# A change to a kernel

A Trainium2 kernel in raw Bass. Each change is traced through the code before it is run; then its result is given, and at the end why.

## The inputs

The reference program's inputs, by name, type and shape:

~~~text
L0_attn_a_x: float32 [4, 512, 256]
L0_attn_a_log_decay: float32 [16]
L0_attn_a_Wq: float32 [256, 256]
L0_attn_a_Wk: float32 [256, 256]
L0_attn_a_Wv: float32 [256, 256]
L0_attn_a_Wo: float32 [256, 256]
L0_attn_a_Wg1: float32 [256, 16]
L0_attn_a_Wg2: float32 [16, 256]
L0_attn_a_norm_w: float32 [256]
L0_attn_b_Wq: float32 [256, 256]
L0_attn_b_Wk: float32 [256, 64]
L0_attn_b_Wv: float32 [256, 64]
L0_attn_b_Wout: float32 [256, 256]
L0_ffn_gate_weight: float32 [32, 256]
L0_ffn_gate_up_proj: float32 [32, 192, 256]
L0_ffn_down_proj: float32 [32, 256, 96]
~~~

## The kernel

This version passes the check below. Parts that the changes do not touch are left out, as marked.

~~~python
from contextlib import ExitStack, contextmanager
import concourse.bass as bass
import numpy as np
from concourse import mybir
F32 = mybir.dt.float32
F32R = mybir.dt.float32r
I32 = mybir.dt.int32
U32 = mybir.dt.uint32
ALU = mybir.AluOpType
ACT = mybir.ActivationFunctionType
AX = mybir.AxisListType
P = 128
B, N, D = 4, 512, 256
TT = N // P
NT = B * TT
KD = D // P
H, HD = 16, 16
KV = 4
G = H // KV
PAD = 32
E, TOPK, KEEP = 32, 8, 0.8
INTER = 96
QKV = D + 2 * KV * HD
ROW = D + 2 * E
# ... lines 25 to 29 left out
STORED = DUMMY + E * P
PARTS_AT = 212960
# ... lines 32 to 37 left out
AREA = 4 * TT * H * HD + TT * QKV + 3 * 4 * TT * KV * HD
# ... lines 39 to 42 left out
    def sem(name):
        given.append(nc.alloc_semaphore(name))
        return given[-1]
# ... lines 46 to 48 left out
class Area:
    def __init__(self, nc, ctx, name, columns):
        ctx.enter_context(nc.sbuf_tensor(name, [P, columns], F32))
        self.nc, self.name, self.end = nc, name, nc.sbuf_base
        self.start = self.end - 4 * columns
class Placer:
    def __init__(self, area, use):
        self.area, self.use, self.at = area, use, area.start
    def take(self, name, shape, dt):
        size = int(np.prod(shape[1:])) * 4
        v = self.area.nc.alloc_sbuf_tensor_at(f"{self.use}_{name}", shape, dt, offset=self.at)
        self.at += (size + 31) // 32 * 32
        assert self.at <= self.area.end
        return v
def loaded_parts(nc, ctx, name, shape):
    hi = ctx.enter_context(nc.sbuf_tensor(f"{name}_hi", shape, F32R))
    area = Area(nc, ctx, f"{name}_area", int(np.prod(shape[1:])))
    return Parts(hi, Placer(area, name).take("lo", shape, F32R)), Placer(area, name).take("raw", shape, F32)
class Steps:
    def __init__(self, eng, sem, base=0):
        self.eng, self.sem, self.base, self.n = eng, sem, base, 0
# ... lines 70 to 74 left out
class Parts:
    def __init__(self, hi, lo):
        self.hi, self.lo = hi, lo
    def __getitem__(self, i):
        return Parts(self.hi[i], self.lo[i])
def product(nc, out, stationary, moving, start, stop):
    pairs = [(s, m, sp, mp) for s, m in zip(stationary, moving) for sp, mp in PASSES]
    for i, (s, m, sp, mp) in enumerate(pairs):
        last = nc.tensor.matmul(out, s.hi if sp == "hi" else s.lo, m.hi if mp == "hi" else m.lo,
# ... lines 84 to 90 stand in the diff
    HT2 = TT // 2
    W = HT2 * P
# ... lines 93 to 99 stand in the diff
            return ctx.enter_context(nc.sbuf_tensor(f"a_{n}", shape, dt))
        def sem(n):
            return signal(f"a_{n}")
        def parts(n, shape):
            return Parts(sb(n + "_hi", shape, F32R), sb(n + "_lo", shape, F32R))
# ... lines 105 to 110 left out
        norm_w = sb("norm_w", [P, D])
        ld_heads = sb("ld_heads", [P, H])
        ld_rows = sb("ld_rows", [P, KD])
        gap = sb("gap", [P, P])
# ... lines 115 to 121 stand in the diff
        k_decay = sb("k_decay", [P, H])
# ... lines 123 to 129 stand in the diff
        v_pad = sb("v_pad", [P, TT, H, PAD])
        g1 = sb("g1", [P, W])
# ... lines 132 to 138 stand in the diff
        o_t = sb("o_t", [P, 2, N])
        og = sb("og", [P, 2, D])
        sq = sb("sq", [P, D])
        ss = sb("ss", [P, H])
# ... lines 143 to 146 left out
        og_t = parts("og_t", [P, KD, P])
        norm = Norm(nc, sb, signal, "a_ln", xn, HT2)
        vec = sem("vec")
        early_loaded, const_loaded, late_loaded = sem("early_loaded"), sem("const_loaded"), sem("late_loaded")
        w_hi_done, w_lo_done = sem("w_hi_done"), sem("w_lo_done")
        k_left_done, decay_raw, decay_done = sem("k_left_done"), sem("decay_raw"), sem("decay_done")
        v_zero, root_set = sem("v_zero"), sem("root_set")
        q_ready, q_sb, k_ready, k_sb = sem("q_ready"), sem("q_sb"), sem("k_ready"), sem("k_sb")
# ... lines 155 to 163 stand in the diff
        scaled, normed = sem("scaled"), sem("normed")
        og_turned, og_hi, og_lo = sem("og_turned"), sem("og_hi"), sem("og_lo")
        y_ready, y_added = sem("y_ready"), sem("y_added")
        bank_front, banks_route, bank_y, bank_turned = 0, [ps[:, 1, :]] * 4, 2, 3
        bank_s, bank_o, bank_kv = 4, 6, 7
        ident_loaded = sem("ident_loaded")
        early = [(w_qkv, w_qkv_raw, d["Wqkv"]), (w_g1, w_g1_raw, d["Wg1"])]
# ... lines 171 to 177 stand in the diff
        def exists(chunk):
            return not isinstance(chunk, int) or 0 <= chunk < NT
        def first(b):
            return isinstance(b, int) and b == 0
        def last(b):
            return isinstance(b, int) and b == B - 1
        def batches(body):
            for b in range(B):
                body(b)
        def steps_at(unit):
            for f in range(B - 1):
                step = unit - (f + 1) * UNITS - FINAL
                if 0 <= step < routing.STEPS:
                    yield step, f
        def scatters_at(unit):
            for f in range(B - 1):
                at = 2 * (unit - (f + 1) * UNITS - FINAL - routing.PLACED)
# ... lines 195 to 197 left out
        def next_half(u, b):
            nth = u // STEPS_AHEAD + 1
            return 2 * b + nth, nth % 2
        def front_of(s, g):
            if isinstance(g, int) and g == 0:
                return ps[:, (bank_front, bank_y, bank_turned)[(s - 1) % 3], :]
            return ps[:, bank_front, :]
        def is_next(u, b):
            return not (last(b) and u >= STEPS_AHEAD)
        def x_half(g, h, b):
            return X[:, bass.ds(b * TT + h * HT2, HT2), :]
        def split_loaded(eng, loads, loaded):
            eng.wait_ge(loaded, 16 * len(loads))
            for w, raw, _ in loads:
# ... lines 212 to 218 left out
        def _(sp):
            first_loads(sp, 0)
            sp.dma_start(ident[:, :], d["ident"]).then_inc(ident_loaded, 16)
            for _, raw, src in early:
                sp.dma_start(raw[:, :, :], src.rearrange("p (k n) -> p k n", k=KD)).then_inc(early_loaded, 16)
            for dst, src in consts:
                sp.dma_start(dst[:, :], src).then_inc(const_loaded, 16)
# ... lines 226 to 231 stand in the diff
                x = [xt[:, k, :] for k in range(KD)]
                front, alone = front_of(s, g), isinstance(g, int) and g == 0
                if s == 1:
                    if some(g):
                        pe.wait_ge(kv_sb, HT2 * g)
                    for k in range(KD):
                        norm.turn(pe, g, k, ident, front[:, k * W:(k + 1) * W])
                if s in (2, 3):
# ... lines 240 to 242 left out
                    elif not alone:
                        pe.wait_ge(q_sb, g + 1)
# ... lines 245 to 254 left out
                if s in (5, 7):
                    t = (s - 5) // 2
                    if alone:
                        pe.wait_ge(q_sb if t == 0 else g1_sb, 1)
                    else:
                        pe.wait_ge(g1_sb if t == 0 else gate_sb, g + 1)
                    product(nc, front, [xt[:, k, t * P:(t + 1) * P] for k in range(KD)],
                            [w_qkv[:, k, D:3 * D] for k in range(KD)], True, True).then_inc(kv_ready, 1)
                if s == 6:
# ... lines 264 to 266 left out
                    else:
                        pe.wait_ge(kv_sb, HT2 * g + 1)
                    for t in range(HT2):
                        ins = nc.tensor.matmul(front[:, t * D:(t + 1) * D], g1[:, t * P:(t + 1) * P], w_g2[:, :],
                                               start=True, stop=True)
# ... lines 272 to 287 stand in the diff
                if some((TT - 1) * b + n):
                    pe.wait_ge(outer_masked, (TT - 1) * b + n)
                for m in range(KD):
                    ins = nc.tensor.matmul(ps[:, bank_kv, m * HH * PAD:(m + 1) * HH * PAD],
                                           k_dec[:, n % 2, m * P:(m + 1) * P],
                                           v_pad[:, n, m * HH:(m + 1) * HH, :], start=True, stop=True)
                ins.then_inc(outer_ready, 1)
            def output(i, b):
                n, q = i // QUADS, i % QUADS
                c = TT * b + n
                if q == 0:
                    pe.wait_ge(kv_sb, c + 1)
# ... lines 300 to 305 left out
                    if n >= 1:
                        pe.wait_ge(dec_ready, 2 * (c + 1))
# ... lines 308 to 312 left out
                pe.wait_ge(weight_ready, UNITS * b + i + 1)
# ... lines 314 to 358 left out
            def route(unit):
                for step, f in steps_at(unit):
                    if (step, f) == (0, 0):
                        pe.wait_ge(tables_loaded, 16 * routing.TABLES)
                    routing.tensor(pe, step, f, banks_route)
            pe.wait_ge(ident_loaded, 16)
            for s in range(STEPS_AHEAD):
                if s == 6:
                    pe.wait_ge(const_loaded, 16 * len(consts))
                project(s, 0)
            batches(body)
            output(UNITS - 1, B - 1)
            for u in range(UNITS, UNITS + DRAIN):
                finish(u // QUADS, u % QUADS, B - 1)
                route(UNITS * (B - 1) + u)
        @block.scalar
        def _(act):
            def project(s, g, h):
                front, cols = front_of(s, g), slice(h * W, (h + 1) * W)
                if s == 1:
                    act.wait_ge(norm.turned, KD * (g + 1))
                    nc.scalar.copy(xt.hi[:, :, :],
# ... lines 381 to 388 stand in the diff
                                         ACT.Silu).then_inc(k_sb, 1)
                if s == 4:
                    act.wait_ge(g1_ready, g + 1)
                    nc.scalar.copy(g1[:, :], front[:, 0:W]).then_inc(g1_sb, 1)
                if s in (5, 7):
                    t = (s - 5) // 2
                    act.wait_ge(kv_ready, HT2 * g + t + 1)
                    nc.scalar.activation(k_tok[:, HT2 * h + t, :], front[:, 0:D], ACT.Silu)
                    nc.scalar.activation(v_pad[:, HT2 * h + t, :, 0:HD],
                                         front[:, D:2 * D].rearrange("p (h e) -> p h e", e=HD),
                                         ACT.Silu).then_inc(kv_sb, 1)
                if s == 6:
                    act.wait_ge(gate_ready, g + 1)
                    nc.scalar.activation(gate[:, HT2 * h:HT2 * (h + 1), :],
                                         front.rearrange("p (t n) -> p t n", t=HT2),
                                         ACT.Sigmoid).then_inc(gate_sb, 1)
            def finish(n, q, b):
                c = TT * b + n
                if q == 0 and exists(c - 1):
                    act.wait_ge(o_ready, c)
                    if some(c - 2):
                        act.wait_ge(o_turned, c - 2)
                    nc.scalar.copy(o_t[:, (n - 1) % 2, :], ps[:, bank_o, :]).then_inc(o_sb, 1)
                if q == 3 and exists(c - 2):
                    act.wait_ge(og_turned, c - 1)
                    if some(c - 2):
# ... lines 415 to 434 stand in the diff
                        project(u % STEPS_AHEAD, g, h)
                    route(UNITS * b + u)
            def route(unit):
                for step, f in steps_at(unit):
                    routing.scalar(act, step, f, banks_route)
            split_loaded(act, early, early_loaded)
            for s in range(STEPS_AHEAD):
                project(s, 0, 0)
                if s == 1:
                    act.wait_ge(const_loaded, 16 * len(consts))
                    for h in range(H):
                        ins = nc.scalar.activation(decay[:, h, :], gap[:, :], ACT.Exp, scale=ld_heads[:, h:h + 1])
                    ins.then_inc(decay_raw, 1)
                    for m in range(KD):
                        nc.scalar.activation(q_decay[:, m, :], ahead[:, :], ACT.Exp, scale=ld_rows[:, m:m + 1])
                    act.wait_ge(k_left_done, 1)
                    nc.scalar.activation(k_decay[:, :], k_left[:, :], ACT.Exp)
                    nc.scalar.activation(chunk_decay[:, :], ld_rows[:, :], ACT.Exp,
                                         scale=float(P)).then_inc(decay_raw, 1)
                    act.wait_ge(v_zero, 1)
            split_loaded(act, late, late_loaded)
            batches(body)
            for u in range(UNITS, UNITS + DRAIN):
                finish(u // QUADS, u % QUADS, B - 1)
# ... lines 459 to 475 stand in the diff
                    heads = slice(q * HH, (q + 1) * HH)
                    pool.wait_ge(ms_ready, c - 1)
                    if some(c - 2):
# ... lines 479 to 481 left out
                if q == 2 and exists(c - 1):
                    pool.wait_ge(og_ready, c)
                    if some(c - 1):
                        pool.wait_ge(ss_ready, c - 1)
                    nc.gpsimd.tensor_tensor(sq[:, :], og[:, (n - 1) % 2, :], og[:, (n - 1) % 2, :],
# ... lines 487 to 496 stand in the diff
                    route(UNITS * b + u)
            def route(unit):
                for step, f in steps_at(unit):
                    routing.gpsimd(pool, step, f)
                for f, k in scatters_at(unit):
                    routing.scatter(pool, f, k, xs_dram)
            norm.exponent(pool)
            routing.exponent(pool)
            nc.gpsimd.memset(root[:, :], -0.5).then_inc(root_set, 1)
# ... lines 506 to 513 stand in the diff
                route(UNITS * (B - 1) + u)
        @block.vector
        def _(dve):
            def statistics(g, h, b):
# ... lines 518 to 520 left out
            def project(s, g, h, b):
                if s == 0:
                    norm.scale(dve, g, x_half(g, h, b))
                if s == 1:
                    dve.wait_ge(norm.hi_ready, KD * (g + 1))
                    nc.vector.tensor_tensor(xt.lo[:, :, :], front_of(s, g).rearrange("p (k n) -> p k n", k=KD),
                                            xt.hi[:, :, :].bitcast(F32), ALU.subtract).then_inc(norm.lo_ready, KD)
            def decayed(n, b):
                c = TT * b + n
                dve.wait_ge(kv_sb, c + 1)
                dve.wait_ge(q_sb, 2 * b + n // HT2 + 1)
                if some(c - 1):
                    dve.wait_ge(o_ready, c - 1)
                nc.vector.tensor_tensor(k_dec[:, n % 2, :].rearrange("p (h e) -> p h e", e=HD),
                                        k_tok[:, n, :].rearrange("p (h e) -> p h e", e=HD),
                                        k_decay[:, :, None].broadcast_to([P, H, HD]),
                                        ALU.mult).then_inc(dec_ready, 1)
                nc.vector.tensor_tensor(q_dec[:, n % 2, :, :], q_t[:, :, n * P:(n + 1) * P], q_decay[:, :, :],
                                        ALU.mult).then_inc(dec_ready, 1)
# ... lines 540 to 548 stand in the diff
                    dve.wait_ge(o_ready, TT * b)
                    dve.wait_ge(state_ready, (TT - 2) * b)
                if n >= 1 and some((TT - 2) * b + n - 1):
                    dve.wait_ge(state_ready, (TT - 2) * b + n - 1)
                dst = state[:, 1, :, :] if n == 0 else outer[:, :, :]
                ins = nc.vector.tensor_tensor(dst, ps[:, bank_kv, :].rearrange("p (m c) -> p m c", m=KD),
                                              diagonal[:, None, :].broadcast_to([P, KD, HH * PAD]), ALU.mult)
# ... lines 556 to 566 left out
            def finish(n, q, b):
# ... lines 568 to 576 left out
                if q == 1 and exists(c - 1):
                    dve.wait_ge(o_turned, c)
                    dve.wait_ge(gate_sb, 2 * b + (n - 1) // HT2 + 1)
                    if some(c - 2):
                        dve.wait_ge(normed, c - 2)
                    src = ps[:, bank_turned, :].rearrange("p (h e) -> p h e", e=PAD)[:, :, 0:HD]
                    nc.vector.tensor_tensor(og[:, (n - 1) % 2, :].rearrange("p (h e) -> p h e", e=HD), src,
                                            gate[:, (n - 1) % TT, :].rearrange("p (h e) -> p h e", e=HD),
                                            ALU.mult).then_inc(og_ready, 1)
                if q == 2 and exists(c - 2):
                    rows = og[:, n % 2, :].rearrange("p (h e) -> p h e", e=HD)
                    dve.wait_ge(rrms_ready, 2 * (c - 1))
                    nc.vector.tensor_tensor(rows, rows, rrms[:, :, None].broadcast_to([P, H, HD]),
                                            ALU.mult).then_inc(scaled, 1)
# ... lines 591 to 593 left out
                    nc.vector.tensor_tensor(og_norm[:, :], og[:, n % 2, :], norm_w[:, :], ALU.mult).then_inc(normed, 1)
                if q == 3 and exists(c - 1):
                    dve.wait_ge(sq_ready, c)
                    nc.vector.tensor_reduce(ss[:, :], sq[:, :].rearrange("p (h e) -> p h e", e=HD),
                                            AX.X, ALU.add).then_inc(ss_ready, 1)
# ... lines 599 to 601 left out
                    nc.vector.tensor_scalar(ms[:, :], ss[:, :], 1.0 / HD, 1e-5, ALU.mult, ALU.add).then_inc(ms_ready, 1)
            def route(unit):
                for step, f in steps_at(unit):
                    if step == 0:
                        dve.wait_ge(y_added, TT * (f + 1))
                    if (step, f) == (0, 0):
                        dve.wait_ge(tables_loaded, 16 * routing.TABLES)
                    routing.vector(dve, step, f, banks_route)
            def body(b):
                for u in range(UNITS):
# ... lines 612 to 623 left out
                    if u % STEPS_AHEAD == STEPS_AHEAD - 1 and not last(b):
                        if first(b) and u < STEPS_AHEAD:
                            dve.wait_ge(x_loaded[1], 16)
# ... lines 627 to 631 left out
            dve.wait_ge(x_loaded[0], 16)
# ... lines 633 to 637 left out
            dve.wait_ge(const_loaded, 16 * len(consts))
            nc.vector.tensor_scalar(k_left[:, :], ld_heads[:, :], left[:, 0:1], None,
                                    ALU.mult).then_inc(k_left_done, 1)
            dve.wait_ge(decay_raw, 2)
            nc.vector.tensor_tensor(decay[:, :, :], decay[:, :, :], causal[:, None, :].broadcast_to([P, H, P]),
                                    ALU.mult).then_inc(decay_done, 1)
# ... lines 644 to 649 left out
class Norm:
    def __init__(self, nc, take, signal, name, xn, tiles=TT):
        def sb(n, shape):
            return take(f"{name}_{n}", shape, F32)
        def sem(n):
            return signal(f"{name}_{n}")
# ... lines 656 to 685 left out
    def scale(self, eng, f, x):
# ... lines 687 to 689 left out
        for t in range(self.tiles):
            self.nc.vector.tensor_scalar(self.xn[:, t, :], x[:, t, :], self.mean_var[:, t, 0:1],
                                         self.rstd[:, t:t + 1], ALU.subtract, ALU.mult).then_inc(self.xn_ready, 1)
# ... lines 693 to 698 left out
    def high(self, eng, f, k, xt, bank):
        eng.wait_ge(self.turned, KD * f + k + 1)
        self.nc.scalar.copy(xt.hi[:, k, :], bank[:, 0:self.tiles * P]).then_inc(self.hi_ready, 1)
# ... lines 702 to 723 left out
class Routing:
    STEPS = 15
    PLACED = 13
    RINGS = 2
    ALL = TT * TOPK
    def __init__(self, nc, take, signal, name, X, ident, tables, rows, xt, tab, pads, index):
        def sb(n, shape, dt=F32):
            return take(f"{name}_{n}", shape, dt)
        def sem(n):
            return signal(f"{name}_{n}")
        self.nc, self.X, self.ident, self.tables = nc, X, ident, tables
        self.rows, self.xt, self.tab, self.pads, self.index = rows, xt, tab, pads, index
# ... lines 736 to 764 left out
        self.before = sb("before", [P, TT + 1, E])
# ... lines 766 to 794 left out
        self.scattered = [sem(f"scattered{f}") for f in range(B)]
# ... lines 796 to 822 left out
        nc, ps = self.nc, banks
# ... lines 824 to 851 left out
    def scalar(self, act, step, f, banks):
        nc = self.nc
        if step in (4, 5):
            k = step - 4
            act.wait_ge(self.turned, KD * f + k + 1)
            nc.scalar.copy(self.xt[:, k, :], banks[k]).then_inc(self.xt_ready, 1)
# ... lines 858 to 860 left out
    def vector(self, dve, step, f, banks):
# ... lines 862 to 875 left out
        if step == 2:
# ... lines 877 to 879 left out
            rows = self.x_rows(f)
            for t in range(TT):
                nc.vector.tensor_scalar(rows[:, t, 0:D], self.X[:, f * TT + t, :], self.mean_var[:, t, 0:1],
                                        self.rstd[:, t:t + 1], ALU.subtract, ALU.mult).then_inc(self.xn_ready, 1)
# ... lines 884 to 902 left out
        if step == 8:
# ... lines 904 to 907 left out
            src = tables.carry[:, :] if f == 0 else self.before[:, TT, :]
# ... lines 909 to 977 left out
        for n, (after, tiles) in enumerate(PHASES):
# ... lines 979 to 1071 left out
class Results:
    RING = 2
    FOLDS = TOPK.bit_length() - 1
    def __init__(self, nc, sem, X, ys, slots, parts, y_dram):
        self.nc, self.X, self.ys, self.slots, self.parts, self.y_dram = nc, X, ys, slots, parts, y_dram
# ... lines 1077 to 1087 left out
    def scatter(self, pool, u):
        i = self.at(u)
        for j in range(2):
            self.nc.gpsimd.indirect_dma_start(
                self.y_dram, bass.IndirectOffsetOnAxis(self.slots[:, i, j:j + 1].bitcast(U32), 0), self.ys[:, i, j, :],
                None, bounds_check=NT * P * TOPK - 1, oob_is_err=False).then_inc(self.scattered[i], 16)
    def load(self, sp, t):
        if t >= self.RING:
            sp.wait_ge(self.added, t - self.RING + 1)
        rows = self.y_dram[t * P * TOPK:(t + 1) * P * TOPK, :].rearrange("(p r) n -> p r n", r=TOPK)
        sp.dma_start(self.parts[:, t % self.RING, :, :], rows).then_inc(self.loaded[t % self.RING], 16)
    def add(self, dve, t):
        dve.wait_ge(self.loaded[t % self.RING], 16 * (t // self.RING + 1))
        parts, left = self.parts[:, t % self.RING, :, :], TOPK
# ... lines 1102 to 1106 left out
        self.nc.vector.tensor_tensor(self.X[:, t, :], self.X[:, t, :], parts[:, 0, :], ALU.add).then_inc(self.added, 1)
def experts(nc, ident, ps, name, routing, w_gu, w_d, xs_dram, results, steps_at, scatters_at, results_at, loads_at,
            adds_at, out_rows, wait_weights):
    RING = 8
    PAIRS = TILES // 2
    LAST = len(PHASES) - 1
    GU = 2 * INTER
# ... lines 1114 to 1117 left out
    with ExitStack() as ctx:
        signal = ctx.enter_context(signals(nc))
        def sb(n, shape, dt=F32):
            return ctx.enter_context(nc.sbuf_tensor(f"{name}_{n}", shape, dt))
        def sem(n):
            return signal(f"{name}_{n}")
# ... lines 1124 to 1148 left out
        def _(sp):
            def load(i):
# ... lines 1151 to 1163 left out
                sp.dma_start(xs[:, u % RING, j, :], xs_dram[bass.ds(row, P), :]).then_inc(loaded[u % RING], 16)
# ... lines 1165 to 1179 left out
            def store(t):
                sp.wait_ge(results.added, t + 1)
                sp.dma_start(out_rows[:, t, :], results.X[:, t, :]).then_inc(out_stored, 16)
# ... lines 1183 to 1191 left out
            if out_rows is not None:
                for t in range(NT - results.RING, NT):
                    store(t)
                sp.wait_ge(out_stored, 16 * NT)
# ... lines 1196 to 1249 left out
        def _(act):
# ... lines 1251 to 1255 left out
            def silu(u):
# ... lines 1257 to 1259 left out
                src = ps[:, bank_gu[u % 2], 0:2 * GU].rearrange("p (j n) -> p j n", j=2)[:, :, 0:INTER]
                nc.scalar.activation(gate[:, u % 2, :, :], src, ACT.Silu).then_inc(silu_done, 1)
# ... lines 1262 to 1276 left out
        def _(dve):
            def gated(u):
# ... lines 1279 to 1284 left out
                nc.vector.tensor_tensor(h[:, u % 2, :, 0:INTER], up, gate[:, u % 2, :, :],
                                        ALU.mult).then_inc(h_ready, 1)
# ... lines 1287 to 1321 left out
def attention(nc, X, ident, ps, d, area, routing, xs_dram, results, load_down):
    PAIRS = H // 2
    SRC = 4 * HD
    GROUP = TT * 2
    UNITS = KV * GROUP
    ROT = D + KV * HD
    HEADS = H + KV
    LAG = 2
    RING = LAG + 1
    LATE = 6
    with ExitStack() as ctx:
        signal = ctx.enter_context(signals(nc))
        def sb(n, shape, dt=F32):
            return ctx.enter_context(nc.sbuf_tensor(f"b_{n}", shape, dt))
        def sem(n):
            return signal(f"b_{n}")
# ... lines 1338 to 1343 left out
        xt = Parts(sb("xt_hi", [P, KD, N], F32R), sb("xt_lo", [P, KD, N], F32R))
# ... lines 1345 to 1354 left out
        q_t = sb("q_t", [P, PAIRS, N], F32R)
        k_t = sb("k_t", [P, 2 * KV, N], F32R)
# ... lines 1357 to 1367 left out
        vec, const_loaded, zeroed, root_set = sem("vec"), sem("const_loaded"), sem("zeroed"), sem("root_set")
# ... lines 1369 to 1387 left out
        consts = [(w_out_raw[:, :, :].rearrange("p k n -> p (k n)"), d["Wout"]),
# ... lines 1389 to 1398 left out
        def last(b):
            return isinstance(b, int) and b == B - 1
# ... lines 1401 to 1442 left out
        def _(sp):
            sp.dma_start(w_qkv_raw[:, :], d["WqkvB"]).then_inc(w_loaded, 16)
            for dst, src in consts:
                sp.dma_start(dst, src).then_inc(const_loaded, 16)
# ... lines 1447 to 1450 left out
            sp.wait_ge(q_turned, PAIRS * B)
            sp.wait_ge(k_turned, PAIRS * B)
            sp.wait_ge(v_copied, KV * B)
            load_down(sp)
        @block.tensor
        def _(pe):
# ... lines 1457 to 1474 left out
            def turn(f, i):
# ... lines 1476 to 1487 left out
                for t in range(TT):
                    rows = q_stack[:, t * H + 2 * i:t * H + 2 * i + 2, :].rearrange("p r c -> p (r c)")
# ... lines 1490 to 1492 left out
                for t in range(TT):
                    src = k_stack[:, t * KV + g, (1 - low) * SRC:(1 - low) * SRC + P]
# ... lines 1495 to 1534 left out
            def turn_heads(y, b):
                if y == 0:
                    pe.wait_ge(head_ready, KV * (b + 1))
                if last(b):
                    pe.wait_ge(exp_done, UNITS * B)
# ... lines 1540 to 1566 left out
            def body(b, more):
                for u in range(UNITS):
# ... lines 1569 to 1581 left out
                    for step, f in steps_at(u, b):
                        if step == 4:
                            pe.wait_ge(qkv_sb, TT * min(b + 2, B))
# ... lines 1585 to 1597 left out
        def _(act):
# ... lines 1599 to 1619 left out
            def q_out(f, i):
                act.wait_ge(q_turned, PAIRS * f + i + 1)
                nc.scalar.copy(q_t[:, i, :], ps[:, turn_bank(f, i), :]).then_inc(q_parts, 1)
# ... lines 1623 to 1630 left out
            def body(b, more):
                for u in range(UNITS):
# ... lines 1633 to 1646 left out
                    nc.scalar.activation(probs[:, u % RING, :, :], ps[:, 2 * (u % 2):2 * (u % 2) + 2, :], ACT.Exp,
                                         scale=float(HD) ** -0.5).then_inc(exp_done, 1)
# ... lines 1649 to 1652 left out
            act.wait_ge(const_loaded, 16 * len(consts))
# ... lines 1654 to 1662 left out
        def _(pool):
            def prepare(slot, f):
                if slot == 1 and not first(f):
                    norm.invert(pool, f)
                if 11 <= slot < 11 + TT:
                    t = slot - 11
                    pool.wait_ge(qkv_sb, TT * f + t + 1)
                    nc.gpsimd.tensor_tensor(squares[:, t, :], raw[:, t, 0:ROT], raw[:, t, 0:ROT],
                                            ALU.mult).then_inc(squares_done, 1)
# ... lines 1672 to 1700 left out
        def _(dve):
            half = HD // 2
            def rotate(t, f, steps):
                def table(v, o, n):
                    return v[:, t, None, o:o + n].broadcast_to([P, HEADS, n])
                rows, cos_term, sin_term = (v[:, t, 0:ROT].rearrange("p (h e) -> p h e", e=HD)
                                            for v in (raw, term1, term2))
                if first(f) and t == 0:
                    dve.wait_ge(const_loaded, 16 * len(consts))
# ... lines 1710 to 1718 left out
            def prepare(slot, f, done):
# ... lines 1720 to 1744 left out
                if slot == 17:
                    dve.wait_ge(rrms_ready, f + 1)
                    nc.vector.tensor_tensor(raw_q, raw_q, rrms[:, 0, :, None].broadcast_to([P, TT, D]), ALU.mult)
                    nc.vector.tensor_tensor(raw_k, raw_k, rrms[:, 1, :, None].broadcast_to([P, TT, KV * HD]),
                                            ALU.mult).then_inc(rotated, 1)
# ... lines 1750 to 1772 left out
            def k_out(f, i):
                dve.wait_ge(k_turned, PAIRS * f + i + 1)
                nc.vector.tensor_copy(k_t[:, i, :], ps[:, turn_bank(f, i) + 1, :]).then_inc(k_parts, 1)
# ... lines 1776 to 1780 left out
            def normalise(g, b):
# ... lines 1782 to 1787 left out
                nc.vector.tensor_tensor(by_head(heads[:, :, :])[:, :, g * G:(g + 1) * G, :], values[:, :, :, 0:HD],
                                        rsum[:, :, :, None].broadcast_to([P, TT, G, HD]),
                                        ALU.mult).then_inc(head_ready, 1)
# ... lines 1791 to 1849 left out
def program(nc, d, out):
    x_rows = d["x"].rearrange("b (t p) n -> p (b t) n", p=P)
    out_rows = out.rearrange("b (t p) n -> p (b t) n", p=P)
    with ExitStack() as ctx:
        signal = ctx.enter_context(signals(nc))
        def sb(n, shape, dt=F32):
            return ctx.enter_context(nc.sbuf_tensor(n, shape, dt))
        X = sb("X", [P, NT, D])
        ident = sb("ident", [P, P])
        ps = ctx.enter_context(nc.psum_tensor("ps", [P, 8, N], F32))
        w_gu = sb("w_gu", [P, KD, WIDE])
        area = Area(nc, ctx, "area", AREA)
        w_d = {use: Placer(area, use).take("w_d", [P, E * D], F32) for use in ("f", "g")}
        tables = Tables(nc, sb)
        rows = sb("route_rows", [P, Routing.RINGS, TT, ROW])
# ... lines 1865 to 1868 left out
        xs_dram = nc.dram_tensor("expert_rows", (STORED, ROW), F32, kind="Internal").ap()
        y_dram = nc.dram_tensor("result_rows", (NT * P * TOPK, D), F32, kind="Internal").ap()
        slots = sb("result_slots", [P, RESULTS, 2], I32)
        ys = nc.alloc_sbuf_tensor_at("ys", [P, RESULTS, 2, D], F32, offset=RESULTS_AT)
        parts = nc.alloc_sbuf_tensor_at("parts", [P, Results.RING, TOPK, D], F32, offset=PARTS_AT)
        x_loaded = [signal(f"x_loaded{i}") for i in range(2)]
        tables_loaded, pad_loaded = signal("tables_loaded"), signal("pad_loaded")
# ... lines 1876 to 1883 left out
        def load_down(sp, use):
            sp.dma_start(w_d[use][:, :], d["Wdown"]).then_inc(down_loaded[use], 16)
        def first_loads(sp, part):
            if part == 0:
                sp.dma_start(X[:, 0:TT, :], x_rows[:, 0:TT, :]).then_inc(x_loaded[0], 16)
                return
            sp.dma_start(X[:, TT:NT, :], x_rows[:, TT:NT, :]).then_inc(x_loaded[1], 16)
            for dst, src in loads:
# ... lines 1892 to 1898 stand in the diff
        def steps_at(u):
            if u < Routing.STEPS:
                yield u, B - 1
        def scatters_at(u, scattered):
            left = (Routing.ALL - scattered) // 2
            if u < left:
                yield B - 2, scattered + 2 * u
                yield B - 2, scattered + 2 * u + 1
            at = 2 * (u - Routing.PLACED)
            if left <= u and 0 <= at < Routing.ALL:
                yield B - 1, at
# ... lines 1910 to 1932 left out
        for use in ("f", "g"):
            with signals(nc) as of_routing, ExitStack() as held:
                def take(n, shape, dt=F32):
                    return held.enter_context(nc.sbuf_tensor(n, shape, dt))
                routing = Routing(nc, take, of_routing, f"{use}_route", X, ident, tables, rows, route_xt, tab, pads,
# ... lines 1938 to 1944 stand in the diff
                    scattered = 18
                final = use == "g"
                experts(nc, ident, ps, use, routing, w_gu, w_d[use], xs_dram, results, steps_at,
                        lambda u: scatters_at(u, scattered), lambda u: results_at(u, scattered, final),
# ... lines 1949 to 1951 left out
def halves(w):
    return np.ascontiguousarray(w.reshape(KD, P, -1).transpose(1, 0, 2).reshape(P, -1))
def columns(w, n):
    out = np.zeros((w.shape[0], n), w.dtype)
    out[:, :w.shape[1]] = w
    return out
def constants():
# ... lines 1959 to 1967 left out
    c["iota"] = i.astype(f)[:, None].copy()
    c["first_row"] = np.broadcast_to((np.arange(E) * ROOM + 1).astype(f), (P, E)).copy()
    c["carry"] = c["first_row"] * (i == 0).astype(f)[:, None]
    j = np.arange(NT)
    c["whole"] = np.broadcast_to((P * (j + 1)).astype(f), (P, NT)).copy()
    c["part"] = np.broadcast_to((P * j + 1).astype(f), (P, NT)).copy()
    c["dummy"] = (DUMMY + P * np.maximum(i - 2 * E, 0)).astype(f)[:, None].copy()
    c["shift"] = (P * i).astype(f)[:, None] - c["dummy"]
    c["first"] = c["first_row"] - f(1)
    c["expert"] = np.broadcast_to(np.tile(np.arange(E), CLASSES).astype(f), (P, CLASSES * E)).copy()
    c["pad_rows"] = np.zeros((P, ROW), f)
# ... lines 1979 to 1986 stand in the diff
    for name, v in (("sin", np.concatenate([-sin, sin], 1)), ("cos", np.concatenate([cos, cos], 1))):
        c[name] = v.reshape(TT, P, HD).transpose(1, 0, 2).reshape(P, -1).astype(f)
    return {k: np.ascontiguousarray(v) for k, v in c.items()}
def layout(v):
    a = {"x": v["L0_attn_a_x"]}
    p = "L0_attn_a_"
    a["Wqkv"] = halves(np.concatenate([v[p + "Wq"], v[p + "Wk"], v[p + "Wv"]], 1))
# ... lines 1994 to 1996 left out
    a["norm_w"] = np.broadcast_to(v[p + "norm_w"], (P, D))
# ... lines 1998 to 2018 left out
~~~

## The check

Each version is built for the chip and then run in the instruction-level simulator with its race detector on. The run must end, and the outputs must be finite and agree with the reference within bounds. A version can fail by a data race, a semaphore race, a deadlock, NaN or inf, wrong values, a read of memory that it has not written, or a refusal by the build. The simulator fills memory that was never written with NaN and refuses most reads of bytes that still belong to an earlier tile. The race detector takes semaphore waits and drains, with what follows from them, as order. Queue order serves between TensorE's matmuls and transposes, except in the row-tile case below; on another engine it does not order a compute instruction's write after an earlier compute instruction's read, whatever the distance. It also counts as data races, when nothing orders them, two engines on one PSUM bank and 32-partition quadrant, reads included; two matmuls from different row tiles of one tiling mode into one bank and quadrant; and two Pool instructions in which different Q7 cores both read or both write the same 16 partitions, the cores being counted from each operand's start partition. A wait on an engine's compute instruction covers its earlier compute instructions. Most reads of SBUF or PSUM bytes last written under another tensor's name are refused, padding included.

## Change 1, to the kernel above

~~~diff
--- before.py
+++ after.py
@@ -84,7 +84,7 @@
                                 start=start and i == 0, stop=stop and i == len(pairs) - 1,
                                 skip_group_check=True)
     return last
-def lightning(nc, X, ident, ps, d, routing, xs_dram, tables_loaded, first_loads, x_loaded):
+def lightning(nc, X, ident, ps, d, area, routing, xs_dram, tables_loaded, first_loads, load_down, x_loaded):
     HH = H // KD
     QUADS = H // 4
     UNITS = QUADS * TT
@@ -93,7 +93,6 @@
     STEPS_AHEAD = UNITS // 2
     DRAIN = 11
     FINAL = 2 * QUADS + 2
-    BY_ACT = 40
     with ExitStack() as ctx:
         signal = ctx.enter_context(signals(nc))
         def sb(n, shape, dt=F32):
@@ -115,7 +114,7 @@
         causal = sb("causal", [P, P])
         ahead = sb("ahead", [P, P])
         left = sb("left", [P, 1])
-        head_rows = sb("head_rows", [P, HH])
+        parity = sb("parity", [P, 2])
         diagonal = sb("diagonal", [P, HH * PAD])
         decay = sb("decay", [P, H, P])
         q_decay = sb("q_decay", [P, KD, P])
@@ -123,7 +122,8 @@
         k_left = sb("k_left", [P, H])
         chunk_decay = sb("chunk_decay", [P, KD])
         xn = sb("xn", [P, HT2, D])
-        xt = parts("xt", [P, KD, W])
+        early_only = Placer(area, "a")
+        xt = Parts(early_only.take("xt_hi", [P, KD, W], F32R), early_only.take("xt_lo", [P, KD, W], F32R))
         q_t = sb("q_t", [P, KD, N])
         k_t = sb("k_t", [P, KD, N])
         k_tok = sb("k_tok", [P, TT, D])
@@ -132,7 +132,7 @@
         gate = sb("gate", [P, TT, D])
         k_dec = sb("k_dec", [P, 2, D])
         q_dec = sb("q_dec", [P, 2, KD, P])
-        q_mask = sb("q_mask", [P, 2, 4, P])
+        q_par = sb("q_par", [P, KD, 2, N])
         weights = sb("weights", [P, 2, 4, P])
         state = sb("state", [P, 2, KD, HH * PAD])
         outer = sb("outer", [P, KD, HH * PAD])
@@ -155,9 +155,8 @@
         kv_ready, kv_sb = sem("kv_ready"), sem("kv_sb")
         g1_ready, g1_sb = sem("g1_ready"), sem("g1_sb")
         gate_ready, gate_sb = sem("gate_ready"), sem("gate_sb")
-        dec_ready, mask_ready = sem("dec_ready"), sem("mask_ready")
+        dec_ready = sem("dec_ready")
         score_ready, weight_ready = sem("score_ready"), sem("weight_ready")
-        mask_copied = sem("mask_copied")
         outer_ready, outer_masked, state_ready = sem("outer_ready"), sem("outer_masked"), sem("state_ready")
         o_ready, o_sb, o_turned, og_ready = sem("o_ready"), sem("o_sb"), sem("o_turned"), sem("og_ready")
         sq_ready, ss_ready, ms_ready, rrms_ready = sem("sq_ready"), sem("ss_ready"), sem("ms_ready"), sem("rrms_ready")
@@ -171,7 +170,7 @@
         late = [(w_o, w_o_raw, d["Wo"])]
         consts = [(w_g2, d["Wg2"]), (norm_w, d["norm_w"]), (ld_heads, d["ld_heads"]), (ld_rows, d["ld_rows"]),
                   (gap, d["gap"]), (causal, d["causal"]), (ahead, d["ahead"]), (left, d["left"]),
-                  (head_rows, d["head_rows"]), (diagonal, d["diagonal"])]
+                  (parity, d["parity"]), (diagonal, d["diagonal"])]
         block = ctx.enter_context(nc.Block())
         def some(count):
             return not isinstance(count, int) or count > 0
@@ -226,6 +225,8 @@
             for _, raw, src in late:
                 sp.dma_start(raw[:, :, :], src.rearrange("p (k n) -> p k n", k=KD)).then_inc(late_loaded, 16)
             first_loads(sp, 1)
+            sp.wait_ge(kv_sb, NT)
+            load_down(sp)
         @block.tensor
         def _(pe):
             def project(s, g):
@@ -272,16 +273,16 @@
                     ins.then_inc(gate_ready, 1)
             def scores(i, b):
                 n, q = i // QUADS, i % QUADS
-                if UNITS * b + i < BY_ACT:
-                    pe.wait_ge(mask_ready, UNITS * b + i + 1)
-                else:
-                    pe.wait_ge(mask_copied, UNITS * b + i - BY_ACT + 1)
                 if q == 0 and n % HT2 == 0:
+                    pe.wait_ge(q_sb, 2 * b + n // HT2 + 1)
                     pe.wait_ge(k_sb, 2 * b + n // HT2 + 1)
-                if some(UNITS * b + i - 1):
-                    pe.wait_ge(weight_ready, UNITS * b + i - 1)
-                nc.tensor.matmul(ps[:, bank_s + q % 2, :], k_t[:, q // 2, n * P:(n + 1) * P],
-                                 q_mask[:, q % 2, :, :], start=True, stop=True).then_inc(score_ready, 1)
+                if some(UNITS * b + i):
+                    pe.wait_ge(weight_ready, UNITS * b + i)
+                for r in range(2):
+                    rows = slice(P // 2 * (q % 2) + P // 4 * r, P // 2 * (q % 2) + P // 4 * (r + 1))
+                    ins = nc.tensor.matmul(ps[:, bank_s + r, 0:2 * P], k_t[rows, q // 2, n * P:(n + 1) * P],
+                                           q_par[rows, q // 2, :, n * P:(n + 1) * P], start=True, stop=True)
+                ins.then_inc(score_ready, 1)
             def outer_product(n, b):
                 pe.wait_ge(dec_ready, 2 * (TT * b + n) + 1)
                 pe.wait_ge(kv_sb, TT * b + n + 1)
@@ -381,8 +382,11 @@
                                    front.rearrange("p (k n) -> p k n", k=KD)).then_inc(norm.hi_ready, KD)
                 if s == 2:
                     act.wait_ge(q_ready, g + 1)
-                    nc.scalar.activation(q_t[:, :, cols], front.rearrange("p (m n) -> p m n", m=KD),
-                                         ACT.Silu).then_inc(q_sb, 1)
+                    src = front.rearrange("p (m n) -> p m n", m=KD)
+                    nc.scalar.activation(q_t[:, :, cols], src, ACT.Silu)
+                    for j in range(2):
+                        ins = nc.scalar.activation(q_par[:, :, j, cols], src, ACT.Silu, scale=parity[:, j:j + 1])
+                    ins.then_inc(q_sb, 1)
                 if s == 3:
                     act.wait_ge(k_ready, g + 1)
                     nc.scalar.activation(k_t[:, :, cols], front.rearrange("p (m n) -> p m n", m=KD),
@@ -415,20 +419,8 @@
                         act.wait_ge(y_ready, c - 2)
                     nc.scalar.copy(og_t.hi[:, :, :],
                                    ps[:, bank_y, 0:D].rearrange("p (k n) -> p k n", k=KD)).then_inc(og_hi, 1)
-            def mask(unit):
-                if BY_ACT <= unit < B * UNITS:
-                    u = unit % UNITS
-                    n, q = u // QUADS, u % QUADS
-                    if q == 0 and n % HT2 == 0:
-                        act.wait_ge(q_sb, 2 * (unit // UNITS) + n // HT2 + 1)
-                    act.wait_ge(score_ready, unit - 1)
-                    for j in range(4):
-                        ins = nc.scalar.activation(q_mask[:, q % 2, j, :], q_t[:, q // 2, n * P:(n + 1) * P], ACT.Copy,
-                                                   scale=head_rows[:, (q % 2) * 4 + j:(q % 2) * 4 + j + 1])
-                    ins.then_inc(mask_copied, 1)
             def body(b):
                 for u in range(UNITS):
-                    mask(UNITS * b + u + 1)
                     finish(u // QUADS, u % QUADS, b)
                     if is_next(u, b):
                         g, h = next_half(u, b)
@@ -459,17 +451,6 @@
                 route(UNITS * (B - 1) + u)
         @block.gpsimd
         def _(pool):
-            def mask(u, b):
-                if UNITS * b + u >= BY_ACT:
-                    return
-                n, q = u // QUADS, u % QUADS
-                if q == 0 and n % HT2 == 0:
-                    pool.wait_ge(q_sb, 2 * b + n // HT2 + 1)
-                if some(UNITS * b + u - 1):
-                    pool.wait_ge(score_ready, UNITS * b + u - 1)
-                src = q_t[:, q // 2, n * P:(n + 1) * P][:, None, :].broadcast_to([P, 4, P])
-                rows = head_rows[:, (q % 2) * 4:(q % 2) * 4 + 4][:, :, None].broadcast_to([P, 4, P])
-                nc.gpsimd.tensor_tensor(q_mask[:, q % 2, :, :], src, rows, ALU.mult).then_inc(mask_ready, 1)
             def finish(n, q, b):
                 c = TT * b + n
                 if q in (0, 1) and exists(c - 2):
@@ -487,10 +468,6 @@
                                             ALU.mult).then_inc(sq_ready, 1)
             def body(b):
                 for u in range(UNITS):
-                    if u + 1 < UNITS:
-                        mask(u + 1, b)
-                    elif not last(b):
-                        mask(0, b + 1)
                     finish(u // QUADS, u % QUADS, b)
                     if u % STEPS_AHEAD == STEPS_AHEAD - 1 and not last(b):
                         norm.invert(pool, 2 * b + u // STEPS_AHEAD + 2)
@@ -506,8 +483,6 @@
             pool.wait_ge(root_set, 1)
             norm.invert(pool, 0)
             norm.invert(pool, 1)
-            pool.wait_ge(const_loaded, 16 * len(consts))
-            mask(0, 0)
             batches(body)
             for u in range(UNITS, UNITS + DRAIN):
                 finish(u // QUADS, u % QUADS, B - 1)
@@ -540,9 +515,10 @@
             def weigh(u, b):
                 q = u % QUADS
                 dve.wait_ge(score_ready, UNITS * b + u + 1)
-                nc.vector.tensor_tensor(weights[:, q % 2, :, :],
-                                        ps[:, bank_s + q % 2, :].rearrange("p (j c) -> p j c", j=4),
-                                        decay[:, 4 * q:4 * q + 4, :], ALU.mult).then_inc(weight_ready, 1)
+                nc.vector.tensor_tensor(weights[:, q % 2, :, :].rearrange("p (r j) c -> p r (j c)", r=2),
+                                        ps[:, bank_s:bank_s + 2, 0:2 * P],
+                                        decay[:, 4 * q:4 * q + 4, :].rearrange("p (r j) c -> p r (j c)", r=2),
+                                        ALU.mult).then_inc(weight_ready, 1)
             def own_blocks(n, b):
                 dve.wait_ge(outer_ready, (TT - 1) * b + n + 1)
                 if n == 0 and not first(b):
@@ -1892,7 +1868,6 @@
                 sp.dma_start(dst, src).then_inc(tables_loaded, 16)
             sp.dma_start(tables.pad_rows[:, :], d["pad_rows"]).then_inc(pad_loaded, 16)
             sp.dma_start(w_gu[:, :, :], d["Wgu"].rearrange("p (k n) -> p k n", k=KD)).then_inc(gu_loaded, 16)
-            load_down(sp, "f")
             sp.wait_ge(pad_loaded, 16)
             sp.dma_start(xs_dram[DUMMY:STORED, :].rearrange("(b p) n -> p b n", p=P),
                          tables.pad_rows[:, None, :].broadcast_to([P, E, ROW])).then_inc(dummy_stored, 16)
@@ -1938,7 +1913,8 @@
                                   index)
                 results = Results(nc, lambda n: signal(f"{use}_result_{n}"), X, ys, slots, parts, y_dram)
                 if use == "f":
-                    lightning(nc, X, ident, ps, d, routing, xs_dram, tables_loaded, first_loads, x_loaded)
+                    lightning(nc, X, ident, ps, d, area, routing, xs_dram, tables_loaded, first_loads,
+                              lambda sp: load_down(sp, "f"), x_loaded)
                     scattered = 8
                 else:
                     attention(nc, X, ident, ps, d, area, routing, xs_dram, held_results, lambda sp: load_down(sp, "g"))
@@ -1979,8 +1955,8 @@
     c["pad_rows"][:, D + E:] = NOWHERE
     t = np.arange(TT)
     c["slot"] = (TOPK * (t[None, :] * P + i[:, None]) - TOPK * t[None, :] - 1).astype(f)
-    c["head_rows"] = (i[:, None] // HD == np.arange(P // HD)[None, :]).astype(f)
-    c["diagonal"] = np.repeat(c["head_rows"], PAD, axis=1)
+    c["parity"] = (i[:, None] // HD % 2 == np.arange(2)[None, :]).astype(f)
+    c["diagonal"] = np.repeat((i[:, None] // HD == np.arange(P // HD)[None, :]).astype(f), PAD, axis=1)
     scale = f(10000.0) ** (np.arange(0, HD, 2, dtype=f) / f(HD))
     angle = np.arange(N, dtype=f)[:, None] * (f(1.0) / scale)[None, :]
     sin, cos = np.sin(angle), np.cos(angle)
~~~

### Trace

1. The diff, in order.
 - `lightning` gains `area` and `load_down`; `BY_ACT` goes.
 - `head_rows` [P,8] becomes `parity` [P,2].
 - `xt` moves into `area` through `Placer(area, "a")`.
 - `q_mask` goes and `q_par` [P,KD,2,N] comes.
 - Semaphores `mask_ready` and `mask_copied` go.
 - `consts` keeps its length.
 - SP waits on `kv_sb` and then loads `w_d["f"]`.
 - `scores` becomes two 32-row matmuls into banks 4 and 5.
 - ScalarE step 2 writes `q_t` and two `q_par` slices.
 - The ScalarE and Pool `mask` functions go, with the Pool wait on `const_loaded`.
 - `weigh` reads two half banks.
 - `load_down` leaves `first_loads`, and the constants are rewritten.

2. Space. `xt` frees 2 x KD x W x 4 = 2 x 2 x 256 x 4 = 4096 bytes per partition. `q_mask` frees 2 x 4 x 128 x 4 = 4096. `q_par` takes 2 x 2 x 512 x 4 = 8192. `parity` needs no more than `head_rows`. The net growth is zero. The area has 4096 + 1536 + 3072 = 8704 columns; `xt` needs 1024 and `w_d` needs 32 x 256 = 8192, so both fit.

3. `xt` under its new name. Its bytes are the first 4 KiB of `area`, shared with `w_d["f"]`. Does anything land there earlier? The old `load_down(sp, "f")` in `first_loads` is deleted, so `w_d` is not loaded until `sp.wait_ge(kv_sb, NT)`. `xt.hi` is written by the ScalarE copy and `xt.lo` by VectorE, both before the projections, as names `a_xt_hi` and `a_xt_lo`. `loaded_parts` builds its own Areas, so its Placers do not collide.

4. Is `kv_sb >= 16` late enough? Each half adds one at s=5 and one at s=7. Halves g run 0 to 7: `is_next` stops after b=3, u=7, where g = 2*3+1 = 7. The total is 16, reached only by s=7 of g=7. That activation waited `kv_ready` 2*7+1+1 = 16, posted by the last product that reads `xt`. Step 6 uses `g1`, not `xt`, and it comes before s=7 in any case. The DMA therefore follows every read, and those reads follow every write. Only ScalarE increments the semaphore, so no rival increments meet this wait. The wait sits at the end of the printed SP stream, after `first_loads(sp, 1)`, so it blocks no load the projections need.

5. First use of `parity`. The ScalarE prologue waits for `const_loaded` after s==1, and s==2 is the first reader. Scale [P,1] is a legal pointer operand by the Trainium skill's ScalarE page, which gives `func(scale * in + bias)`. With scale 0 or 1 this yields Silu(0)=0 or Silu(x), so masking before Silu equals masking after it. Source and destination are both [P,2,256].

6. Front bank reuse around step 2. `q_sb` is now on the third activation. The next PE writers wait on `q_sb` (s=5 alone waits `q_sb` 1; the non-alone s in (2,3) branch waits g+1). A wait on the last activation covers the two before it, so PE does not overwrite the bank under a read.

7. Overwrite of `q_par`. For b, u=2 writes half 1 and u=10 writes half 0 of b+1. Do scores still read? Half 0 is read by units 0 to 7, half 1 by units 8 to 15. ScalarE waits `q_ready` g+1, posted by a PE product at u=10 (or u=2 of the next batch). The earlier scores stand before it on PE, and a wait covers them. The first read waits `q_sb` 2*b + n//2 + 1: unit 0 needs 1, unit 8 needs 2, unit 56 (b=3, n=2) needs 8. All are reached by earlier projections.

8. The matmuls. For q=0, rows are 0-31 and 32-63; for q=1, 64-95 and 96-127. Operands start together, and the skill's TensorE page allows 0/32/64/96 as row positions. Whether the builder has a narrower rule for 96 is not shown. Output is [128,256] fp32, 1 KiB of one bank. Both row tiles of a pair go to different banks (4+r). Does unit i meet unit i-1 in one bank from another row tile? `weight_ready >= UNITS*b + i` means weigh(i-1) finished, and that waited `score_ready` i, which sits on the second matmul and covers the first. So writes are ordered with the earlier writes and with VectorE's reads.

9. Heads. Rows in block m=q//2, half q%2, group r hold heads 4q+2r and 4q+2r+1; `i // HD % 2` picks j. Bank 4+r, columns j*128, is head 4q+2r+j. `weigh` maps (r j) onto `weights` and `decay[4q:4q+4]` in the same order. For q=3, r=1, j=1 that is head 15, rows 112-127 of m=1. `start=True` on each suits the single matmul per bank. VectorE has one PSUM input, [P,2,256], matching the other two shapes.

10. Does the tighter wait close a cycle? The body of PE is left out. The prologue issues no scores, and `output(UNITS - 1, B - 1)` follows the batches, which points to scores(u) and then output(u-1). Output(u-1) already needs weigh(u-1). `weigh(u-1)` waits only scores(u-1) in the lines shown. The new wait asks for the same event slightly sooner; nothing printed shows VectorE needing PE work in between. Overwriting `weights[q%2]` in weigh(u) still follows output(u-2) through `score_ready`.

11. Waits lost with `mask`. Pool loses `q_sb`, `score_ready` and `const_loaded`. Its remaining reads of `og` and `ms` have `og_ready` and `ms_ready`, and its write of `sq` has `ss_ready`; it reads no const in printed lines. ScalarE loses `score_ready`, but its `k_t` and `q_t` overwrites wait `k_ready` and `q_ready`. VectorE's read of `q_t` in `decayed` reaches PE through `dec_ready` 2*(c+1) at n=1 and n=3, hence ScalarE through `q_ready`.

12. `diagonal` is rebuilt from the same expression, so its values are unchanged. `parity` is contiguous fp32 [P,2], as the DMA expects.

13. Weighing. The riskiest access is the DMA of `w_d["f"]` over `xt`; `sp.wait_ge(kv_sb, NT)` closes it. Second is the sharing of banks 4 and 5 by successive row tiles, closed by the `weight_ready` wait. What remains open is the unseen PE order and any builder rule on row 96. The forecast is a pass.

Verdict before the run: it passes the check (chance of passing: 79 in 100).

### Result

The version passed the check. It also gave the right result on a Trainium2 chip.

## Why change 1 passed

A near version failed with a data race:

~~~text
PsumBankConflict: PSUM bank conflict (core 0): DVE READ(ps) and the earlier PE WRITE(ps) both use PSUM bank 4, partitions 0-31, and nothing orders them: the earlier instruction is PE instruction #51 and engine DVE is only synchronized with PE instructions through #50.
Prior Instruction I-164 :  PE Matmult wait:S[a_score_ready]>=1 out=[dt.float32@ps_set+2304:[[4096, 128], [1, 256]]] in=[dt.float32@a_q_par_set+131072:[[2048, 32], [512, 2], [1, 128]], dt.float32@a_k_t_set+65536:[[1024, 32], [1, 128]]] start_tensor_calc=True stop_tensor_calc=True tile_size=(32, 128) tile_position=(64, 0) 
[cut]
~~~

From that version to this one:

~~~diff
--- before.py
+++ after.py
@@ -202,6 +202,4 @@
                 return ps[:, (bank_front, bank_y, bank_turned)[(s - 1) % 3], :]
             return ps[:, bank_front, :]
-        def scores_of(q, r):
-            return ps[:, bank_s + r, q % 2 * 2 * P:(q % 2 + 1) * 2 * P]
         def is_next(u, b):
             return not (last(b) and u >= STEPS_AHEAD)
@@ -279,11 +277,9 @@
                     pe.wait_ge(q_sb, 2 * b + n // HT2 + 1)
                     pe.wait_ge(k_sb, 2 * b + n // HT2 + 1)
-                if some(UNITS * b + i - 1):
-                    pe.wait_ge(weight_ready, UNITS * b + i - 1)
                 if some(UNITS * b + i):
-                    pe.wait_ge(score_ready, UNITS * b + i)
+                    pe.wait_ge(weight_ready, UNITS * b + i)
                 for r in range(2):
                     rows = slice(P // 2 * (q % 2) + P // 4 * r, P // 2 * (q % 2) + P // 4 * (r + 1))
-                    ins = nc.tensor.matmul(scores_of(q, r), k_t[rows, q // 2, n * P:(n + 1) * P],
+                    ins = nc.tensor.matmul(ps[:, bank_s + r, 0:2 * P], k_t[rows, q // 2, n * P:(n + 1) * P],
                                            q_par[rows, q // 2, :, n * P:(n + 1) * P], start=True, stop=True)
                 ins.then_inc(score_ready, 1)
@@ -521,5 +517,5 @@
                 dve.wait_ge(score_ready, UNITS * b + u + 1)
                 nc.vector.tensor_tensor(weights[:, q % 2, :, :].rearrange("p (r j) c -> p r (j c)", r=2),
-                                        ps[:, bank_s:bank_s + 2, q % 2 * 2 * P:(q % 2 + 1) * 2 * P],
+                                        ps[:, bank_s:bank_s + 2, 0:2 * P],
                                         decay[:, 4 * q:4 * q + 4, :].rearrange("p (r j) c -> p r (j c)", r=2),
                                         ALU.mult).then_inc(weight_ready, 1)
~~~

Every unit now writes the same two banks: `ps[:, bank_s + r, 0:2 * P]` gives banks 4 and 5, where the kernel before alternated `bank_s + q % 2` by unit. The writing row tiles change too, from the two in partitions 0-63 for even q to the two in 64-127 for odd q. The easiest break is therefore unit i's matmul entering bank 4 while VectorE still reads unit i-1 there. `pe.wait_ge(weight_ready, UNITS * b + i)` keeps it right: that count needs `weigh` of unit i-1 finished, which itself waited for that unit's `score_ready`. One wait orders PE against the read and against the earlier row tile.

The near version gave alternate units separate column halves of the same banks and waited only `weight_ready` at i-1 plus `score_ready` at i. Its message shows that gap: the matmul with `wait:S[a_score_ready]>=1` and `tile_position=(64, 0)`, unit 1's first, writes bank 4 at +2304, while VectorE reads bank 4, partitions 0-31, synchronized with PE only through #50. Disjoint columns do not help; the check and the Trainium skill's PSUM page both count bank and 32-partition quadrant, not address. The reading instruction is not named; it is likely unit 0's `weigh`.

The trace in hindsight. The forecast was right, and step 8 decided it: it asks whether successive units meet in one bank and closes that with `weight_ready`. Step 4's count stands: eight halves, two increments each, make 16, equal to `NT`. Step 2's 8704 columns, and its two times 4096 bytes freed against 8192 taken, also recount.

Step 10 inferred the order of PE's left-out body from the prologue and tail; the pass settles that no cycle arises. Step 8 left open a builder rule on row 96; the build and chip run settle that. Step 11 rested partly on unprinted Pool lines. Step 13 ranked the weight load over `xt` first and the shared banks second; the near run shows a failure at the second, while moving that load earlier is not run.

To carry over. When a change makes consecutive units share a PSUM bank, check that each new matmul waits for the previous unit's reader to finish, since separate columns of one bank and quadrant still conflict; where the row tile changes too, check that the earlier matmul is also covered.
